# A change to a kernel

A Trainium2 kernel in raw Bass. Each change is traced through the code before it is run; then its result is given, and at the end why.

## The inputs

From the reference program:

~~~python
kernel_name = 'mk_flamingo_gated_d1_seqx_r2_ee2f4d'
~~~

The reference program's inputs, by name, type and shape:

~~~text
x: float32 [2, 2048, 512]
ctx_1024: float32 [2, 77, 512]
g_xattn: float32 [1]
g_ffn: float32 [1]
L0_xattn_Wq: float32 [512, 512]
L0_xattn_bq: float32 [512]
L0_xattn_Wk: float32 [512, 512]
L0_xattn_bk: float32 [512]
L0_xattn_Wv: float32 [512, 512]
L0_xattn_bv: float32 [512]
L0_xattn_Wo: float32 [512, 512]
L0_xattn_bo: float32 [512]
L0_ffn_w1: float32 [2048, 512]
L0_ffn_b1: float32 [2048]
L0_ffn_w2: float32 [512, 2048]
L0_ffn_b2: float32 [512]
~~~

## The kernel

This version passes the check below. Parts that the changes do not touch are left out, as marked.

~~~python
from contextlib import ExitStack
import concourse.bass as bass
from concourse import mybir
F32 = mybir.dt.float32
F32R = mybir.dt.float32r
BF16 = mybir.dt.bfloat16
INT8 = mybir.dt.int8
ALU = mybir.AluOpType
ACT = mybir.ActivationFunctionType
AX = mybir.AxisListType
P = 128
D = 512
KD = D // P
HEADS = 16
DK = D // HEADS
B = 2
S = 2048
NK = 77
F = 2048
MF = F // P
CH = 512
TT = CH // P
NT = B * S // P
NC = B * S // CH
PAIRS = HEADS // 2
GROUPS = HEADS // 4
# ... lines 27 to 29 left out
EPS = 1e-5
# ... lines 31 to 37 left out
def idle_turns(nc, sh, bank, n):
    for _ in range(n):
        nc.tensor.transpose(sh.ps[:, bank, 0:P], sh.ident[:], sh.ident[:])
def program(nc, x, x_t, ctx_t, wq_t, wk_t, wv_t, wo_t, bq, bk, bv, bo, w1_t, b1, w2_t, b2, g_xattn, g_ffn,
            eye, group_ones, out):
    with ExitStack() as whole:
        def keep(name, shape, dt=F32):
            return whole.enter_context(nc.sbuf_tensor(name, shape, dt))
        def sem(name):
            return whole.enter_context(nc.semaphore(name))
        sh = Shared()
        sh.x1 = keep("x1", [P, NT, D])
        sh.w1_i8 = keep("w1_i8", [P, KD, F], INT8)
        sh.ident = keep("ident", [P, P])
        sh.b1 = keep("b1_sb", [P, MF])
        sh.gate = keep("gate", [P, 2])
        sh.mean2 = keep("mean2", [P, NT])
        sh.rstd2 = keep("rstd2", [P, NT])
        sh.amax2 = keep("amax2", [P, NT])
        sh.sw1 = keep("sw1", [P, 1])
        sh.sw2 = keep("sw2", [P, 1])
        sh.x1_out = sem("x1_out")
        sh.h_in = [[sem(f"h_in{s}_{q}") for q in range(MF // MQ)] for s in range(2)]
        sh.h_in_kept = [[sem(f"h_in_kept{s}_{q}") for q in range(MF // MQ)] for s in range(2)]
        sh.x1_in = [sem(f"x1_in{s}") for s in range(2)]
        sh.ps = whole.enter_context(nc.psum_tensor("ps", [P, 8, 512], F32))
        sh.x1_dram = nc.dram_tensor("x1_dram", [NC, P, TT, D], F32, kind="Internal").ap()
        sh.h_dram = nc.dram_tensor("h_dram", [NC - KEPT, P, MF, CH], F32, kind="Internal").ap()
        with ExitStack() as early:
            sh.w1_q = early.enter_context(nc.sbuf_tensor("w1_q", [P, KD, F], BF16))
        with ExitStack() as attn:
            def sb(name, shape, dt=F32):
                return attn.enter_context(nc.sbuf_tensor(name, shape, dt))
            sh.wq_hi = sb("wq_hi", [P, KD, D], F32R)
            sh.wq_lo = sb("wq_lo", [P, KD, D], F32R)
            sh.wo_hi = sb("wo_hi", [P, KD, D], F32R)
            sh.wo_lo = sb("wo_lo", [P, KD, D], F32R)
            sh.k_t1 = sb("k_t1", [P, GROUPS, NK])
            sh.k_hi = sb("k_hi", [P, HEADS, NK], F32R)
            sh.k_lo = sb("k_lo", [P, GROUPS, NK], F32R)
# ... lines 78 to 84 stand in the diff
                      g_ffn, eye, group_ones)
        with ExitStack() as mlp:
# ... lines 87 to 91 left out
            sh.hmax = mlp.enter_context(nc.sbuf_tensor("hmax", [P, NC // 2 * MF + 1], F32))
            hidden(nc, sem, sh, w2_t, b2)
            output(nc, sem, sh, out)
def attention(nc, sem, sh, x, x_t, ctx_t, wq_t, wk_t, wv_t, wo_t, bq, bk, bv, bo, w1_t, b1, g_xattn, g_ffn,
              eye, group_ones):
    ps, x1, prob, v = sh.ps, sh.x1, sh.prob, sh.v
    k_hi, k_lo, wq_hi, wq_lo, wo_hi, wo_lo = sh.k_hi, sh.k_lo, sh.wq_hi, sh.wq_lo, sh.wo_hi, sh.wo_lo
    x_v = x.rearrange("(c t p) d -> c p t d", p=P, t=TT)
    xt_v = x_t.rearrange("(k p) (c n) -> k c p n", p=P, n=CH)
    LAST = NC - 1
    with ExitStack() as own:
        def sb(name, shape, dt=F32):
            return own.enter_context(nc.sbuf_tensor(name, shape, dt))
        st1 = sb("st1", [P, TT, 6])
        mv1 = sb("mv1", [P, TT, 2])
# ... lines 107 to 112 stand in the diff
        xt_lo = sb("xt_lo", [P, KD, CH], F32R)
        q_hi = sb("q_hi", [P, KD, CH], F32R)
        q_lo = sb("q_lo", [P, KD, CH], F32R)
# ... lines 116 to 121 left out
        rsum_g = sb("rsum_g", [P, CH])
# ... lines 123 to 128 left out
        bk_sb = sb("bk_sb", [P, KD])
# ... lines 130 to 133 left out
        RAW_T = 2 * TT
        W1_T = NT - KD * F // D
        wq_raw = prob[:, 2:4, :].rearrange("p s n -> p (s n)").rearrange("p (k n) -> p k n", k=KD)
        wo_raw = sh.w1_i8[:, :, :].rearrange("p k f -> p (k f)").bitcast(F32).rearrange("p (k n) -> p k n", k=KD)
        wk_raw = x1[:, RAW_T:RAW_T + KD, :]
        wv_raw = x1[:, RAW_T + KD:RAW_T + 2 * KD, :]
        w1_raw = flat_x1[:, W1_T * D:].rearrange("p (k f) -> p k f", k=KD)
# ... lines 141 to 147 stand in the diff
        x0_in = [sem(f"x0_in{t}") for t in range(TT)]
        k_in = sem("k_in")
        wq_in = [sem(f"wq_in{k}") for k in range(KD)]
        v_in = sem("v_in")
        wo_in = sem("wo_in")
# ... lines 153 to 158 stand in the diff
        prob_padded = sem("prob_padded")
        k_mm = sem("k_mm")
        k_biased = sem("k_biased")
        k_kept = sem("k_kept")
        v_mm = sem("v_mm")
        v_on = sem("v_on")
# ... lines 165 to 171 stand in the diff
        gates_on = sem("gates_on")
# ... lines 173 to 177 left out
        w1_narrow = sem("w1_narrow")
# ... lines 179 to 181 left out
        k_split_hi = sem("k_split_hi")
        k_split = sem("k_split")
        ln1_stats = sem("ln1_stats")
# ... lines 185 to 192 stand in the diff
        q_scaled = sem("q_scaled")
        xt_hi_on = sem("xt_hi_on")
        xt_lo_on = sem("xt_lo_on")
        q_mm = sem("q_mm")
        q_hi_on = sem("q_hi_on")
        q_lo_on = sem("q_lo_on")
# ... lines 199 to 202 left out
        s_mm = sem("s_mm")
# ... lines 204 to 227 left out
        ln2_mean = sem("ln2_mean")
# ... lines 229 to 236 stand in the diff
            if c == LAST - 1 and t == 3:
                return BC
            return W0 if t % 2 == 0 else W1
# ... lines 240 to 254 stand in the diff
                def as_row(a):
                    return a.rearrange("(o d) -> o d", o=1)
                def slices(a):
                    return a.rearrange("(k p) n -> p k n", p=P)
                def load_x(c):
                    if c >= 2:
                        sp.wait_ge(x_in, 16 * (c - 1))
                    if c * TT >= W1_T:
# ... lines 263 to 273 stand in the diff
                    sp.wait_ge(x1_on, TT * c + TT)
# ... lines 275 to 295 stand in the diff
                load_xt(1, 3)
                sp.wait_ge(k_biased, GROUPS)
                sp.wait_ge(v_on, B)
# ... lines 299 to 312 left out
                store_x1(LAST)
# ... lines 314 to 359 stand in the diff
                    pe.wait_ge(q_hi_on, KD * c + m + 1)
# ... lines 361 to 368 left out
                    mm.then_inc(smax_mm, 1)
# ... lines 370 to 378 stand in the diff
                        mm = nc.tensor.transpose(ps[:, BC, t * P:(t + 1) * P], neg_max[:, t, :], sh.ident[:])
# ... lines 380 to 432 left out
                def project_out(c, t, begin, end):
# ... lines 434 to 436 left out
                    for j in range(begin, end):
# ... lines 438 to 442 left out
                        mm = nc.tensor.matmul(ps[:, bank, :], a[:, k, t * P:(t + 1) * P], w[:, k, :],
                                              start=(j == 0), stop=(j == len(terms) - 1))
                    if end == len(terms):
# ... lines 446 to 494 stand in the diff
                    project_q(i, 1)
                    if batch(i) != batch(i - 1):
                        pe.wait_ge(k_split_hi, 4 * batch(i) + 4)
# ... lines 498 to 542 left out
                def last_steps():
# ... lines 544 to 559 left out
                    for u in range(2 * TT - 1):
                        if u >= TT:
                            pe.wait_ge(x1_on, TT * LAST + u - TT + 1)
                        for k in range(KD):
# ... lines 564 to 579 stand in the diff
            @block.scalar
            def _(act):
                def split_k(b):
                    if b:
                        act.wait_ge(s_mm, PAIRS * (NC // B))
                        act.wait_ge(k_split, b)
                        act.wait_ge(k_kept, 1)
                        src = sh.k_t1[:, :, :]
                    else:
                        act.wait_ge(k_biased, GROUPS)
                        act.wait_ge(k_zeroed, 1)
                        src = k_t[:, :, 0:NK]
# ... lines 592 to 617 stand in the diff
                    nc.scalar.copy(neg_max_t[:, :], ps[:, BC, :]).then_inc(nmt_on, 1)
                def exponentials(c, p):
                    act.wait_ge(s_mm, PAIRS * c + p + 1)
# ... lines 621 to 649 left out
                def centre2(c, t):
# ... lines 651 to 653 left out
                    nc.scalar.activation(cen[:], x1[:, n_, :], ACT.Identity, bias=mv2[:, t, 0:1],
                                         scale=-1.0).then_inc(ln2_cen, 1)
                def round_w1(k):
                    act.wait_ge(w1max_on, KD + 3)
# ... lines 658 to 680 stand in the diff
                    xt_high(1, 1)
# ... lines 682 to 685 left out
                    exponentials(0, 5)
# ... lines 687 to 692 stand in the diff
                def step(i):
# ... lines 694 to 734 left out
                def last_steps():
# ... lines 736 to 746 left out
                    for t in range(TT):
# ... lines 748 to 788 stand in the diff
                        nc.vector.bn_stats(st1[:, t, :], x1[:, c * TT + t, :]).then_inc(ln1_stats, 1)
                    dve.wait_ge(ln1_ve, rstd_value(c) - 1)
                    for t in range(TT):
                        dve.wait_ge(ln1_stats, TT * c + t + 1)
                        nc.vector.bn_aggr(mv1[:, t, :], st1[:, t, :]).then_inc(ln1_aggr, 1)
                def first_stats(t):
                    dve.wait_ge(x0_in[t], 16)
                    nc.vector.bn_stats(st1[:, t, :], x1[:, t, :]).then_inc(ln1_stats, 1)
# ... lines 797 to 826 stand in the diff
                    if m == 0:
                        dve.wait_ge(nmt_mm, c)
                    nc.vector.tensor_reduce(neg_max[:, :, :].rearrange("p t (r j) -> p t r j", j=DK)[:, :, :, m],
                                            ps[:, 0:TT, 0:4 * NK].rearrange("p t (h n) -> p t h n", n=NK),
                                            AX.X, ALU.max, negate=True).then_inc(smax_on, 1)
# ... lines 832 to 891 left out
                def w1_scale():
# ... lines 893 to 895 left out
                    nc.vector.tensor_scalar(sh.sw1[:], wmax[:, 1:2], MIN_RANGE, 1.0 / QP, ALU.max,
                                            ALU.mult).then_inc(sw1_on, 1)
# ... lines 898 to 920 stand in the diff
                    nc.vector.tensor_scalar(sh.bo_gate[:], sh.bo_gate[:], sh.gate[:, 0:1], None,
                                            ALU.mult).then_inc(bog_on, 1)
# ... lines 923 to 925 left out
                def step(i):
# ... lines 927 to 932 left out
                    q_scale(i, 1)
                    token_max(i, 0)
# ... lines 935 to 942 stand in the diff
                    q_low(i, 3)
                    token_max(i, 3)
# ... lines 945 to 971 left out
                def last_steps():
# ... lines 973 to 984 left out
                    for t in range(TT):
# ... lines 986 to 988 left out
                        if t:
# ... lines 990 to 1022 stand in the diff
                last_steps()
            @block.gpsimd
            def _(pool):
                def rstd_1(c):
# ... lines 1027 to 1040 stand in the diff
                    pool.wait_ge(ln2_aggr, TT * c + TT)
                    nc.gpsimd.tensor_tensor(ve2[:], mv2[:, :, 1], eps_t[:], ALU.add).then_inc(ln2_ve, 1)
                    nc.gpsimd.tensor_copy(sh.mean2[:, cols], mv2[:, :, 0]).then_inc(ln2_mean, 1)
# ... lines 1044 to 1058 left out
                def c_low(c, g):
                    pool.wait_ge(c_hi_on, GROUPS * c + g + 1)
                    hi, lo = c_parts(c)
                    nc.gpsimd.tensor_tensor(lo[:, g, :], c_sb[:, g, :], hi[:, g, :].bitcast(F32),
# ... lines 1063 to 1094 stand in the diff
                        add_bias(0, t)
                    xt_low(1, 2)
                    xt_low(1, 3)
                    for t in range(TT):
                        add_bias(1, t)
                    rstd_1(2)
# ... lines 1101 to 1106 stand in the diff
                        for t in range(TT):
# ... lines 1108 to 1131 left out
                def last_steps():
                    for g in range(GROUPS):
# ... lines 1134 to 1152 stand in the diff
                last_steps()
def hidden(nc, sem, sh, w2_t, b2):
    ps, x1, hmax, x1_out = sh.ps, sh.x1, sh.hmax, sh.x1_out
    NJ = NC // 2
    PT = 2 * TT
    RING = 4
# ... lines 1159 to 1164 left out
        def sb(name, shape, dt=F32):
            return own.enter_context(nc.sbuf_tensor(name, shape, dt))
# ... lines 1167 to 1212 left out
        def first_bank(m):
            return (4, 6, 0)[m] if m < 3 else 2 * (m % 2)
# ... lines 1215 to 1243 left out
                def transposes(n, u):
                    pe.wait_ge(xq_on, n - PT + 1)
                    if isinstance(n, int) and n == PT:
                        pe.wait_ge(ident_b_on, 1)
                        pe.wait_ge(h_on, 1)
                    if not isinstance(n, int) or n >= PT + 2:
                        pe.wait_ge(xqt_on, n - PT - 1)
                    bank = ps[:, T0 if u % 2 == 0 else T1, 0:256].bitcast(BF16)
                    for k in range(KD):
                        mm = nc.tensor.transpose(bank[:, k * P:(k + 1) * P], xq[:, u % YS, k * P:(k + 1) * P],
                                                 ident_b[:])
                    mm.then_inc(xqt_mm, 1)
# ... lines 1256 to 1456 left out
    ps, w2_q, h_sb, xo, x1_in = sh.ps, sh.w2_q, sh.h_sb, sh.xo, sh.x1_in
# ... lines 1458 to 1462 left out
        def sb(name, shape, dt=F32):
            return own.enter_context(nc.sbuf_tensor(name, shape, dt))
# ... lines 1465 to 1621 left out
    group_ones = np.zeros((P, GROUPS, DK), np.float32)
    for g in range(GROUPS):
        group_ones[:NK, g, g::GROUPS] = 1.0
    data = {
        "x": np.asarray(x).reshape(B * S, D), "x_t": t(np.asarray(x).reshape(B * S, D)), "ctx_t": t(np.asarray(ctx_1024).reshape(B * NK, D)),
        "wq_t": t(L0_xattn_Wq), "wk_t": t(L0_xattn_Wk), "wv_t": t(L0_xattn_Wv), "wo_t": t(L0_xattn_Wo),
        "bq": columns(L0_xattn_bq), "bk": columns(L0_xattn_bk), "bv": np.asarray(L0_xattn_bv),
        "bo": np.asarray(L0_xattn_bo), "w1_t": t(L0_ffn_w1), "b1": columns(L0_ffn_b1), "w2_t": t(L0_ffn_w2),
        "b2": np.asarray(L0_ffn_b2), "g_xattn": np.asarray(g_xattn), "g_ffn": np.asarray(g_ffn),
# ... lines 1631 to 1640 left out
~~~

## The check

Each version is built for the chip and then run in the instruction-level simulator with its race detector on. The run must end, and the outputs must be finite and agree with the reference within bounds. A version can fail by a data race, a semaphore race, a deadlock, NaN or inf, wrong values, a read of memory that it has not written, or a refusal by the build. The simulator fills memory that was never written with NaN and refuses most reads of bytes that still belong to an earlier tile. The race detector takes semaphore waits and drains, with what follows from them, as order. Queue order serves between TensorE's matmuls and transposes, except in the row-tile case below; on another engine it does not order a compute instruction's write after an earlier compute instruction's read, whatever the distance. It also counts as data races, when nothing orders them, two engines on one PSUM bank and 32-partition quadrant, reads included; two matmuls from different row tiles of one tiling mode into one bank and quadrant; and two Pool instructions in which different Q7 cores both read or both write the same 16 partitions, the cores being counted from each operand's start partition. A wait on an engine's compute instruction covers its earlier compute instructions. Most reads of SBUF or PSUM bytes last written under another tensor's name are refused, padding included.

## Change 1, to the kernel above

~~~diff
--- before.py
+++ after.py
@@ -78,7 +78,7 @@
             sh.v = sb("v", [P, B, D])
             sh.bq = sb("bq_sb", [P, KD])
             sh.bo_gate = sb("bo_gate", [P, D])
-            sh.pick = sb("pick", [P, GROUPS + 2], F32R)
+            sh.pick = sb("pick", [P, GROUPS], F32R)
             sh.ones_g = sb("ones_g", [P, GROUPS, DK])
             sh.prob = sb("prob", [P, SLOTS, 2 * CH])
             attention(nc, sem, sh, x, x_t, ctx_t, wq_t, wk_t, wv_t, wo_t, bq, bk, bv, bo, w1_t, b1, g_xattn,
@@ -107,6 +107,7 @@
         ve1 = sb("ve1", [P, TT])
         rstd1 = sb("rstd1", [P, TT])
         minus_half = sb("minus_half", [P, TT])
+        mean_w = sb("mean_w", [P, 1])
         xr = sb("xr", [P, 2, D])
         row = sb("row", [P, CH])
         xt_hi = sb("xt_hi", [P, KD, CH], F32R)
@@ -141,7 +142,7 @@
         ctx_sb = flat_c[:, 0:KD * B * NK].rearrange("p (k n) -> p k n", k=KD)
         k_t = flat_c[:, 2 * CH:2 * CH + GROUPS * B * NK].rearrange("p (m n) -> p m n", m=GROUPS)
         bv_sb = rsum
-        wq_mean = rsum_g
+        xt0_raw = x1[:, W1_T:W1_T + KD, :]
         rec_t = rsum_g[:, 0:TT * 4 * GROUPS].rearrange("p (t r g) -> p t r g", t=TT, r=4)
         W0, W1, BC, BS = 4, 5, 6, 7
         ident_in = sem("ident_in")
@@ -153,6 +154,8 @@
         w1_in = sem("w1_in")
         late_in = sem("late_in")
         idents_on = sem("idents_on")
+        mean_w_on = sem("mean_w_on")
+        xt0_in = [sem(f"xt0_in{k}") for k in range(KD)]
         k_zeroed = sem("k_zeroed")
         max_zeroed = sem("max_zeroed")
         v_padded = sem("v_padded")
@@ -165,7 +168,6 @@
         w_hi_on = sem("w_hi_on")
         w_lo_on = sem("w_lo_on")
         wmean_mm = sem("wmean_mm")
-        wmean_on = sem("wmean_on")
         wc_on = sem("wc_on")
         wc_hi_on = sem("wc_hi_on")
         wc_lo_on = sem("wc_lo_on")
@@ -185,8 +187,6 @@
         ln1_aggr = sem("ln1_aggr")
         ln1_ve = sem("ln1_ve")
         ln1_rstd = sem("ln1_rstd")
-        xn_on = sem("xn_on")
-        xt_mm = sem("xt_mm")
         xr_in = [sem(f"xr_in{s}") for s in range(2)]
         row_mm = sem("row_mm")
         row_on = sem("row_on")
@@ -229,8 +229,9 @@
         normal_on = sem("normal_on")
         def batch(c):
             return c // (NC // B)
-        def first_bank(t):
-            return (W0, W1, BC, BS)[t]
+        def q_bank(c, m):
+            return W0 + m if c == 0 else (W0 if m % 2 == 0 else W1)
+        MEAN_BANK, ROW0_BANK = 3, 2
         def out_bank(c, t):
             if c == LAST:
                 return t
@@ -240,15 +241,17 @@
         def c_parts(c):
             return (xt_hi, xt_lo) if c == LAST else (c_hi, c_lo)
         def row_bank(n):
-            return BS if n == 1 else BC
+            return (ROW0_BANK, W0)[n] if n < 2 else BC
         def rec_wide(g):
             return rsum if g % 2 == 0 else row
         def rstd_value(c):
-            return c + 2
+            return c + 1
+        def xt_tile(n, k):
+            return xr[:, k % 2, :] if n else xt0_raw[:, k, :]
         def xr_value(n, k):
             return 16 * (2 * (n - 1) + k // 2 + 1)
         def scaled_count(c, m):
-            return KD * (c - 1) + m + 1
+            return KD * c + m + 1
         with nc.Block() as block:
             @block.sync
             def _(sp):
@@ -263,11 +266,9 @@
                         sp.wait_ge(w1_narrow, c - W1_T // TT + 1)
                     sp.dma_start(x1[:, c * TT:(c + 1) * TT, :], x_v[c]).then_inc(x_in, 16)
                 def load_xt(n, k):
-                    if n == 1 and k < 2:
-                        sp.wait_ge(xt_mm, TT)
-                    elif k < 2:
+                    if n >= 2 and k < 2:
                         sp.wait_ge(xt_lo_on, KD * (n - 1) + k + 3)
-                    else:
+                    elif k >= 2:
                         sp.wait_ge(xt_lo_on, KD * n + k - 1)
                     sp.dma_start(xr[:, k % 2, :], xt_v[k, n]).then_inc(xr_in[k % 2], 16)
                 def store_x1(c):
@@ -275,21 +276,25 @@
                     if c:
                         sp.wait_ge(x1_out, 16 * c)
                     sp.dma_start(sh.x1_dram[c], x1[:, c * TT:(c + 1) * TT, :]).then_inc(x1_out, 16)
+                for k in (0, 2):
+                    sp.dma_start(wq_raw[:, k, :], slices(wq_t)[:, k, :]).then_inc(wq_in[k], 16)
                 sp.dma_start(sh.ident[:], eye).then_inc(ident_in, 16)
-                for t in range(TT):
+                for k in (0, 2):
+                    sp.dma_start(xt0_raw[:, k, :], xt_v[k, 0]).then_inc(xt0_in[k], 16)
+                for t in (0, 2):
                     sp.dma_start(x1[:, t, :], x_v[0][:, t, :]).then_inc(x0_in[t], 16)
-                for k in range(KD):
-                    sp.dma_start(wq_raw[:, k, :], slices(wq_t)[:, k, :]).then_inc(wq_in[k], 16)
-                load_x(1)
+                sp.dma_start(wk_raw[:, 0:2, :], slices(wk_t)[:, 0:2, :]).then_inc(k_in, 16)
+                sp.dma_start(wv_raw, slices(wv_t)).then_inc(v_in, 16)
+                sp.dma_start(bv_sb[:], as_row(bv).to_broadcast([P, D])).then_inc(v_in, 16)
+                sp.dma_start(sh.ones_g[:], group_ones).then_inc(v_in, 16)
                 sp.dma_start(sh.gate[:, 0:1], as_row(g_xattn).to_broadcast([P, 1])).then_inc(wo_in, 16)
                 sp.dma_start(sh.gate[:, 1:2], as_row(g_ffn).to_broadcast([P, 1])).then_inc(wo_in, 16)
                 sp.dma_start(wo_raw, slices(wo_t)).then_inc(wo_in, 16)
+                load_x(1)
                 sp.dma_start(sh.bo_gate[:], as_row(bo).to_broadcast([P, D])).then_inc(wo_in, 16)
-                sp.dma_start(wv_raw, slices(wv_t)).then_inc(v_in, 16)
-                sp.dma_start(bv_sb[:], as_row(bv).to_broadcast([P, D])).then_inc(v_in, 16)
-                sp.dma_start(sh.ones_g[:], group_ones).then_inc(v_in, 16)
                 load_xt(1, 0)
                 load_xt(1, 1)
+                sp.wait_ge(xt_lo_on, KD)
                 sp.dma_start(w1_raw, w1_t.rearrange("(k p) f -> p k f", p=P)).then_inc(w1_in, 16)
                 sp.dma_start(sh.b1[:], b1).then_inc(late_in, 16)
                 load_xt(1, 2)
@@ -314,46 +319,53 @@
                 sp.wait_ge(late_in, 16)
             @block.tensor
             def _(pe):
-                def transposes(t):
-                    pe.wait_ge(xn_on, t + 1)
-                    for k in range(KD):
-                        mm = nc.tensor.transpose(ps[:, first_bank(t), k * P:(k + 1) * P],
-                                                 xr[:, t % 2, k * P:(k + 1) * P], sh.ident[:])
-                    mm.then_inc(xt_mm, 1)
                 def row_turn(n):
                     pe.wait_ge(ln1_rstd, rstd_value(n))
                     if n >= 2:
                         pe.wait_ge(c_on, GROUPS * (n - 1))
+                    elif n == 1:
+                        pe.wait_ge(v_on, 1)
                     for t in range(TT):
                         mm = nc.tensor.transpose(ps[:, row_bank(n), t * P:(t + 1) * P],
                                                  rstd1[:, t:t + 1].to_broadcast([P, P]), sh.ident[:])
                     mm.then_inc(row_mm, 1)
                 def weight_means():
-                    pe.wait_ge(w_lo_on, KD)
-                    pe.wait_ge(idents_on, 5)
-                    terms = [(w, k) for w in (wq_hi, wq_lo) for k in range(KD)]
-                    for j, (w, k) in enumerate(terms):
-                        mm = nc.tensor.matmul(ps[:, BC, :], sh.pick[:, GROUPS:GROUPS + 1].to_broadcast([P, P]),
-                                              w[:, k, :], start=(j == 0), stop=(j == len(terms) - 1))
+                    pe.wait_ge(mean_w_on, 1)
+                    for k in range(KD):
+                        pe.wait_ge(wq_in[k], 16)
+                        mm = nc.tensor.matmul(ps[:, MEAN_BANK, :], mean_w[:].to_broadcast([P, P]), wq_raw[:, k, :],
+                                              start=(k == 0), stop=(k == KD - 1))
                     mm.then_inc(wmean_mm, 1)
+                def first_q(m, ks):
+                    for k in ks:
+                        for w, r in ((wq_hi, xt_hi), (wq_hi, xt_lo), (wq_lo, xt_hi)):
+                            if m == 0 and r is xt_hi and w is wq_hi:
+                                pe.wait_ge(wc_hi_on, k + 1)
+                                pe.wait_ge(xt_hi_on, k + 1)
+                            if m == 0 and r is xt_lo:
+                                pe.wait_ge(xt_lo_on, k + 1)
+                            if m == 0 and w is wq_lo:
+                                pe.wait_ge(wc_lo_on, k + 1)
+                            mm = nc.tensor.matmul(ps[:, q_bank(0, m), :], w[:, k, m * P:(m + 1) * P], r[:, k, :],
+                                                  start=(k == 0 and w is wq_hi and r is xt_hi),
+                                                  stop=(k == KD - 1 and w is wq_lo))
+                    if KD - 1 in ks:
+                        mm.then_inc(q_mm, 1)
                 def project_q(c, m):
                     if m >= 2:
                         pe.wait_ge(q_lo_on, KD * c + m - 1)
                     elif c >= 2:
                         pe.wait_ge(x1_on, TT * (c - 2) + m + 1)
-                    elif c == 1:
-                        pe.wait_ge(q_lo_on, m + 3)
+                    elif m == 0:
+                        pe.wait_ge(row_on, 2)
+                    else:
+                        pe.wait_ge(v_on, B)
                     terms = [(w, r, k) for k in range(KD) for w, r in ((wq_hi, xt_hi), (wq_hi, xt_lo),
                                                                        (wq_lo, xt_hi))]
                     for j, (w, r, k) in enumerate(terms):
                         if m == 0 and w is wq_hi and r is xt_hi:
-                            if c == 0:
-                                pe.wait_ge(w_hi_on, k + 1)
-                            else:
-                                pe.wait_ge(xt_lo_on, KD * c + k + 1)
-                        if c == 0 and m == 0 and w is wq_lo:
-                            pe.wait_ge(w_lo_on, k + 1)
-                        mm = nc.tensor.matmul(ps[:, W0 if m % 2 == 0 else W1, :], w[:, k, m * P:(m + 1) * P],
+                            pe.wait_ge(xt_lo_on, KD * c + k + 1)
+                        mm = nc.tensor.matmul(ps[:, q_bank(c, m), :], w[:, k, m * P:(m + 1) * P],
                                               r[:, k, :], start=(j == 0), stop=(j == len(terms) - 1))
                     mm.then_inc(q_mm, 1)
                 def scores_by_token(c, m):
@@ -370,9 +382,9 @@
                 def transpose_max(c):
                     pe.wait_ge(smax_on, KD * c + KD)
                     if c == 0:
-                        pe.wait_ge(v_on, 1)
+                        pe.wait_ge(q_lo_on, KD)
                     elif c < LAST:
-                        pe.wait_ge(row_on, c + 1)
+                        pe.wait_ge(row_on, c + 2)
                     else:
                         pe.wait_ge(c_on, GROUPS * c)
                     for t in range(TT):
@@ -446,49 +458,55 @@
                         mm.then_inc(o_mm, 1)
                 def project_v(b, ks):
                     pe.wait_ge(v_in, 48)
+                    pe.wait_ge(q_lo_on, b + 1)
                     for k in ks:
-                        mm = nc.tensor.matmul(ps[0:NK, BC + b, :], ctx_sb[:, k, b * NK:(b + 1) * NK],
+                        mm = nc.tensor.matmul(ps[0:NK, W0 + b, :], ctx_sb[:, k, b * NK:(b + 1) * NK],
                                               wv_raw[:, k, :], start=(k == 0), stop=(k == KD - 1))
                     if KD - 1 in ks:
                         mm.then_inc(v_mm, 1)
                 def project_k(m):
-                    pe.wait_ge(k_in, 64)
+                    pe.wait_ge(k_in, 80)
+                    bank, at = divmod(m, 3)
                     for k in range(KD):
-                        mm = nc.tensor.matmul(ps[:, m, 0:B * NK], wk_raw[:, k, m * P:(m + 1) * P], ctx_sb[:, k, :],
-                                              start=(k == 0), stop=(k == KD - 1))
+                        mm = nc.tensor.matmul(ps[:, bank, at * B * NK:(at + 1) * B * NK], wk_raw[:, k, m * P:(m + 1) * P],
+                                              ctx_sb[:, k, :], start=(k == 0), stop=(k == KD - 1))
                     mm.then_inc(k_mm, 1)
                 ALL = 3 * KD
                 def first_step():
-                    pe.wait_ge(xt_lo_on, TT)
-                    project_q(0, 0)
-                    weight_means()
-                    project_q(0, 1)
-                    pe.wait_ge(k_split, 1)
+                    for k in range(2):
+                        for m in range(KD):
+                            first_q(m, [k])
+                    first_q(0, [2])
+                    for m in range(GROUPS):
+                        project_k(m)
+                    first_q(0, [3])
+                    row_turn(0)
+                    first_q(1, [2, 3])
+                    first_q(2, [2, 3])
+                    first_q(3, [2, 3])
+                    pe.wait_ge(k_split_hi, 4)
                     scores_by_token(0, 0)
-                    project_q(0, 2)
+                    project_v(0, range(KD // 4))
                     scores_by_token(0, 1)
-                    row_turn(1)
-                    project_q(0, 3)
+                    project_v(0, range(KD // 4, KD))
                     scores_by_token(0, 2)
-                    pe.wait_ge(wmean_on, 1)
-                    project_v(0, range(KD))
+                    project_v(1, range(KD // 2))
                     scores_by_token(0, 3)
-                    pe.wait_ge(row_on, 1)
-                    project_v(1, range(KD // 2))
                     transpose_max(0)
                     pe.wait_ge(idents_on, 4)
+                    pe.wait_ge(k_split, 1)
                     scores_by_key(0, 0)
                     project_v(1, range(KD // 2, KD))
                     pe.wait_ge(prob_padded, 1)
-                    pe.wait_ge(v_on, B)
+                    pe.wait_ge(v_on, 1)
                     for g in range(1, GROUPS):
                         scores_by_key(0, g)
                         values(0, g - 1)
                         sums(0, g - 1)
+                        if g == 2:
+                            row_turn(1)
                 def step(i):
                     older = i >= 2
-                    if i == 1:
-                        pe.wait_ge(wc_lo_on, KD)
                     project_q(i, 0)
                     values(i - 1, GROUPS - 1)
                     sums(i - 1, GROUPS - 1)
@@ -564,16 +582,11 @@
                             nc.tensor.transpose(ps[:, (u + TT) % 8, k * P:(k + 1) * P], x1[:, u, k * P:(k + 1) * P],
                                                 sh.ident[:])
                 pe.wait_ge(ident_in, 16)
-                idle_turns(nc, sh, BS, 30)
-                transposes(0)
-                transposes(1)
-                project_k(0)
-                transposes(2)
-                transposes(3)
-                for m in range(1, GROUPS):
-                    project_k(m)
+                idle_turns(nc, sh, BS, 12)
+                weight_means()
+                idle_turns(nc, sh, BS, 12)
                 first_step()
-                pe.wait_ge(w_lo_on, 2 * KD)
+                pe.wait_ge(w_lo_on, KD)
                 for i in range(1, NC):
                     step(i)
                 last_steps()
@@ -592,26 +605,24 @@
                     for r in range(4):
                         hi = k_hi[DK * r:DK * (r + 1), :, :].rearrange("p (g r) n -> p g r n", r=4)[:, :, r, :]
                         nc.scalar.copy(hi, src[DK * r:DK * (r + 1)]).then_inc(k_split_hi, 1)
-                def first_high(t):
-                    act.wait_ge(xt_mm, t + 1)
-                    nc.scalar.copy(xt_hi[:, :, t * P:(t + 1) * P],
-                                   ps[:, first_bank(t), :].rearrange("p (k n) -> p k n", k=KD)
-                                   ).then_inc(xt_hi_on, 1)
+                def centred_high(k):
+                    act.wait_ge(wc_on, k + 1)
+                    nc.scalar.copy(wq_hi[:, k, :], wq_raw[:, k, :]).then_inc(wc_hi_on, 1)
                 def row_copy(n):
-                    act.wait_ge(row_mm, n)
-                    if n >= 2:
+                    act.wait_ge(row_mm, n + 1)
+                    if n:
                         act.wait_ge(q_scaled, scaled_count(n - 1, KD - 1))
                     nc.scalar.copy(row[:], ps[:, row_bank(n), :]).then_inc(row_on, 1)
                 def xt_high(n, k):
-                    act.wait_ge(q_mm, KD * n)
-                    act.wait_ge(xr_in[k % 2], xr_value(n, k))
-                    nc.scalar.copy(xt_hi[:, k, :], xr[:, k % 2, :]).then_inc(xt_hi_on, 1)
+                    if n:
+                        act.wait_ge(q_mm, KD * n)
+                        act.wait_ge(xr_in[k % 2], xr_value(n, k))
+                    else:
+                        act.wait_ge(xt0_in[k], 16)
+                    nc.scalar.copy(xt_hi[:, k, :], xt_tile(n, k)).then_inc(xt_hi_on, 1)
                 def q_high(c, m):
-                    if c:
-                        act.wait_ge(q_scaled, scaled_count(c, m))
-                    else:
-                        act.wait_ge(q_mm, m + 1)
-                    nc.scalar.activation(q_hi[:, m, :], ps[:, W0 if m % 2 == 0 else W1, :], ACT.Identity,
+                    act.wait_ge(q_scaled, scaled_count(c, m))
+                    nc.scalar.activation(q_hi[:, m, :], ps[:, q_bank(c, m), :], ACT.Identity,
                                          bias=sh.bq[:, m:m + 1]).then_inc(q_hi_on, 1)
                 def max_row(c):
                     act.wait_ge(nmt_mm, c + 1)
@@ -658,23 +669,23 @@
                     nc.scalar.activation(w1_raw[:, k, :], w1_raw[:, k, :], ACT.Copy, bias=MAGIC,
                                          scale=wmax[:, 2:3]).then_inc(w1_rounded, 1)
                 def first_step():
-                    for m in range(KD):
-                        q_high(0, m)
-                        act.wait_ge(wo_in, 64)
-                        if m == 0:
-                            nc.scalar.activation(sh.gate[:], sh.gate[:], ACT.Tanh).then_inc(gates_on, 1)
-                        nc.scalar.copy(wo_hi[:, m, :], wo_raw[:, m, :]).then_inc(w_hi_on, 1)
-                        if m == 2:
-                            row_copy(1)
-                        if m == 0:
-                            act.wait_ge(wmean_mm, 1)
-                            nc.scalar.activation(wq_mean[:], ps[:, BC, :], ACT.Copy,
-                                                 scale=1.0 / D).then_inc(wmean_on, 1)
                     for k in range(KD):
-                        act.wait_ge(q_mm, KD)
-                        act.wait_ge(wc_on, k + 1)
-                        nc.scalar.copy(wq_hi[:, k, :], wq_raw[:, k, :]).then_inc(wc_hi_on, 1)
+                        xt_high(0, k)
+                        centred_high(k)
+                    row_copy(0)
+                    split_k(0)
+                    q_high(0, 0)
+                    q_high(0, 1)
+                    act.wait_ge(wo_in, 64)
+                    nc.scalar.activation(sh.gate[:], sh.gate[:], ACT.Tanh).then_inc(gates_on, 1)
+                    nc.scalar.copy(wo_hi[:, 0, :], wo_raw[:, 0, :]).then_inc(w_hi_on, 1)
+                    q_high(0, 2)
+                    nc.scalar.copy(wo_hi[:, 1, :], wo_raw[:, 1, :]).then_inc(w_hi_on, 1)
+                    q_high(0, 3)
+                    for k in range(2, KD):
+                        nc.scalar.copy(wo_hi[:, k, :], wo_raw[:, k, :]).then_inc(w_hi_on, 1)
                     max_row(0)
+                    act.wait_ge(prob_padded, 1)
                     exponentials(0, 0)
                     exponentials(0, 1)
                     xt_high(1, 0)
@@ -687,6 +698,7 @@
                     c_copy(0, 1)
                     exponentials(0, 6)
                     exponentials(0, 7)
+                    row_copy(1)
                     xt_high(1, 2)
                     xt_high(1, 3)
                     c_copy(0, 2)
@@ -748,41 +760,33 @@
                         act.wait_ge(ln2_aggr, TT * LAST + t + 1)
                         nc.scalar.activation(c_sb[:, t, :], x1[:, TT * LAST + t, :], ACT.Identity,
                                              bias=mv2[:, t, 0:1], scale=-1.0).then_inc(tail_cen, 1)
-                nc.scalar.dma_start(wk_raw, wk_t.rearrange("(k p) n -> p k n", p=P)).then_inc(k_in, 16)
-                nc.scalar.dma_start(ctx_sb, ctx_t.rearrange("(k p) n -> p k n", p=P)).then_inc(k_in, 16)
+                def slices(a):
+                    return a.rearrange("(k p) n -> p k n", p=P)
+                for k in (1, 3):
+                    nc.scalar.dma_start(wq_raw[:, k, :], slices(wq_t)[:, k, :]).then_inc(wq_in[k], 16)
+                for k in (1, 3):
+                    nc.scalar.dma_start(xt0_raw[:, k, :], xt_v[k, 0]).then_inc(xt0_in[k], 16)
                 nc.scalar.dma_start(bk_sb[:], bk).then_inc(k_in, 16)
                 nc.scalar.dma_start(sh.bq[:], bq).then_inc(k_in, 16)
-                for t in range(TT):
-                    first_high(t)
-                for k in range(KD):
-                    act.wait_ge(wq_in[k], 16)
-                    nc.scalar.copy(wq_hi[:, k, :], wq_raw[:, k, :]).then_inc(w_hi_on, 1)
-                split_k(0)
-                act.wait_ge(prob_padded, 1)
+                for t in (1, 3):
+                    nc.scalar.dma_start(x1[:, t, :], x_v[0][:, t, :]).then_inc(x0_in[t], 16)
+                nc.scalar.dma_start(ctx_sb, slices(ctx_t)).then_inc(k_in, 16)
+                nc.scalar.dma_start(wk_raw[:, 2:4, :], slices(wk_t)[:, 2:4, :]).then_inc(k_in, 16)
                 first_step()
                 for i in range(1, NC):
                     step(i)
                 last_steps()
             @block.vector
             def _(dve):
-                def split_k(b):
-                    if b:
-                        dve.wait_ge(s_mm, PAIRS * (NC // B))
-                    src = sh.k_t1[:, :, :] if b else k_t[:, :, 0:NK]
-                    for r in range(4):
-                        dve.wait_ge(k_split_hi, 4 * b + r + 1)
-                        q = slice(DK * r, DK * (r + 1))
-                        hi = k_hi[q, :, :].bitcast(F32).rearrange("p (g r) n -> p g r n", r=4)[:, :, r, :]
-                        last = nc.vector.tensor_tensor(k_lo[q, :, :], src[q], hi, ALU.subtract)
-                    last.then_inc(k_split, 1)
-                def split_wq(k):
-                    dve.wait_ge(w_hi_on, k + 1)
+                def centre_wq(k):
+                    if k == 0:
+                        dve.wait_ge(wmean_mm, 1)
+                    nc.vector.tensor_tensor(wq_raw[:, k, :], wq_raw[:, k, :], ps[:, MEAN_BANK, :],
+                                            ALU.subtract).then_inc(wc_on, 1)
+                def centred_low(k):
+                    dve.wait_ge(wc_hi_on, k + 1)
                     nc.vector.tensor_tensor(wq_lo[:, k, :], wq_raw[:, k, :], wq_hi[:, k, :].bitcast(F32),
-                                            ALU.subtract).then_inc(w_lo_on, 1)
-                def split_wo(k):
-                    dve.wait_ge(w_hi_on, KD + k + 1)
-                    nc.vector.tensor_tensor(wo_lo[:, k, :], wo_raw[:, k, :], wo_hi[:, k, :].bitcast(F32),
-                                            ALU.subtract).then_inc(w_lo_on, 1)
+                                            ALU.subtract).then_inc(wc_lo_on, 1)
                 def stats1(c):
                     dve.wait_ge(x_in, 16 * c)
                     for t in range(TT):
@@ -797,30 +801,19 @@
                 def first_mean(t):
                     dve.wait_ge(ln1_stats, t + 1)
                     nc.vector.bn_aggr(mv1[:, t, :], st1[:, t, :]).then_inc(ln1_aggr, 1)
-                def normalize1(t):
-                    dve.wait_ge(ln1_rstd, t // 2 + 1)
-                    if t >= 2:
-                        dve.wait_ge(xt_mm, t - 1)
-                    nc.vector.tensor_scalar(xr[:, t % 2, :], x1[:, t, :], mv1[:, t, 0:1], rstd1[:, t:t + 1],
-                                            ALU.subtract, ALU.mult).then_inc(xn_on, 1)
-                def first_low(t):
-                    dve.wait_ge(xt_hi_on, t + 1)
-                    cols = slice(t * P, (t + 1) * P)
-                    nc.vector.tensor_tensor(xt_lo[:, :, cols], ps[:, first_bank(t), :].rearrange("p (k n) -> p k n", k=KD),
-                                            xt_hi[:, :, cols].bitcast(F32), ALU.subtract).then_inc(xt_lo_on, 1)
                 def q_scale(c, m):
                     dve.wait_ge(q_mm, KD * c + m + 1)
-                    dve.wait_ge(row_on, c)
-                    bank = ps[:, W0 if m % 2 == 0 else W1, :]
+                    dve.wait_ge(row_on, c + 1)
+                    bank = ps[:, q_bank(c, m), :]
                     nc.vector.tensor_tensor(bank, bank, row[:], ALU.mult).then_inc(q_scaled, 1)
                 def q_low(c, m):
                     dve.wait_ge(q_hi_on, KD * c + m + 1)
-                    nc.vector.scalar_tensor_tensor(q_lo[:, m, :], ps[:, W0 if m % 2 == 0 else W1, :],
+                    nc.vector.scalar_tensor_tensor(q_lo[:, m, :], ps[:, q_bank(c, m), :],
                                                    sh.bq[:, m:m + 1], q_hi[:, m, :].bitcast(F32), ALU.add,
                                                    ALU.subtract).then_inc(q_lo_on, 1)
                 def add_bv(b):
                     dve.wait_ge(v_mm, b + 1)
-                    nc.vector.tensor_tensor(v[0:NK, b, :], ps[0:NK, BC + b, :], bv_sb[0:NK, :], ALU.add
+                    nc.vector.tensor_tensor(v[0:NK, b, :], ps[0:NK, W0 + b, :], bv_sb[0:NK, :], ALU.add
                                             ).then_inc(v_on, 1)
                 def token_max(c, m):
                     dve.wait_ge(smax_mm, KD * c + m + 1)
@@ -898,23 +891,18 @@
                     dve.wait_ge(sw1_on, 1)
                     nc.vector.reciprocal(wmax[:, 2:3], sh.sw1[:]).then_inc(w1max_on, 1)
                 def first_step():
+                    q_scale(0, 0)
                     q_low(0, 0)
-                    stats1(1)
                     dve.wait_ge(max_zeroed, 1)
-                    token_max(0, 0)
-                    q_low(0, 1)
-                    split_wo(0)
-                    token_max(0, 1)
-                    q_low(0, 2)
-                    split_wo(1)
-                    token_max(0, 2)
-                    q_low(0, 3)
+                    for m in range(1, KD):
+                        q_scale(0, m)
+                        token_max(0, m - 1)
+                        q_low(0, m)
+                    token_max(0, 3)
                     dve.wait_ge(v_padded, 1)
                     dve.wait_ge(v_in, 48)
-                    split_wo(2)
                     add_bv(0)
-                    token_max(0, 3)
-                    split_wo(3)
+                    stats1(1)
                     add_bv(1)
                     dve.wait_ge(wo_in, 64)
                     dve.wait_ge(gates_on, 1)
@@ -935,8 +923,6 @@
                     q_low(i, 1)
                     q_scale(i, 2)
                     token_max(i, 1)
-                    if batch(i) != batch(i - 1):
-                        split_k(batch(i))
                     q_low(i, 2)
                     q_scale(i, 3)
                     token_max(i, 2)
@@ -990,33 +976,28 @@
                             tail_amax(t - 1)
                     tail_amax(TT - 1)
                 nc.vector.memset(v[64:P, :, :], 0.0).then_inc(v_padded, 1)
-                nc.vector.memset(sh.pick[:, GROUPS:GROUPS + 2].bitcast(F32), 1.0).then_inc(idents_on, 1)
                 dve.wait_ge(ident_in, 16)
                 for r in range(4):
                     q = slice(DK * r, DK * (r + 1))
-                    nc.vector.tensor_copy(sh.pick[q, 0:GROUPS], sh.ident[q, DK * r:DK * r + GROUPS]).then_inc(idents_on, 1)
-                first_stats(0)
-                first_stats(1)
-                first_mean(0)
-                first_mean(1)
-                first_stats(2)
-                first_stats(3)
-                first_mean(2)
-                first_mean(3)
-                normalize1(0)
-                normalize1(1)
-                normalize1(2)
-                normalize1(3)
+                    nc.vector.tensor_copy(sh.pick[q, :], sh.ident[q, DK * r:DK * r + GROUPS]).then_inc(idents_on, 1)
+                centre_wq(0)
+                centre_wq(1)
+                centred_low(0)
+                centre_wq(2)
+                centred_low(1)
+                centre_wq(3)
+                centred_low(2)
+                centred_low(3)
                 for t in range(TT):
-                    first_low(t)
-                for k in range(KD):
-                    split_wq(k)
-                dve.wait_ge(k_in, 64)
+                    first_stats(t)
+                for t in range(TT):
+                    first_mean(t)
+                dve.wait_ge(k_in, 80)
+                dve.wait_ge(k_mm, GROUPS)
                 for m in range(GROUPS):
-                    dve.wait_ge(k_mm, m + 1)
-                    nc.vector.tensor_scalar(k_t[:, m, :], ps[:, m, 0:B * NK], bk_sb[:, m:m + 1], float(DK) ** -0.5,
+                    bank, at = divmod(m, 3)
+                    nc.vector.tensor_scalar(k_t[:, m, :], ps[:, bank, at * B * NK:(at + 1) * B * NK], bk_sb[:, m:m + 1], float(DK) ** -0.5,
                                             ALU.add, ALU.mult).then_inc(k_biased, 1)
-                split_k(0)
                 first_step()
                 for i in range(1, NC):
                     step(i)
@@ -1027,14 +1008,12 @@
                     pool.wait_ge(ln1_aggr, TT * c + TT)
                     nc.gpsimd.tensor_scalar(ve1[:], mv1[:, :, 1], EPS, 1.0, ALU.add, ALU.mult).then_inc(ln1_ve, 1)
                     pool.wait_ge(ln1_ve, rstd_value(c))
-                    if c == 1:
-                        pool.wait_ge(xn_on, TT)
-                    else:
-                        pool.wait_ge(row_mm, c - 1)
+                    if c:
+                        pool.wait_ge(row_mm, c)
                     nc.gpsimd.tensor_tensor(rstd1[:], ve1[:], minus_half[:], ALU.pow).then_inc(ln1_rstd, 1)
                 def xt_low(n, k):
                     pool.wait_ge(xt_hi_on, KD * n + k + 1)
-                    nc.gpsimd.tensor_tensor(xt_lo[:, k, :], xr[:, k % 2, :], xt_hi[:, k, :].bitcast(F32),
+                    nc.gpsimd.tensor_tensor(xt_lo[:, k, :], xt_tile(n, k), xt_hi[:, k, :].bitcast(F32),
                                             ALU.subtract).then_inc(xt_lo_on, 1)
                 def rstd_2(c):
                     cols = slice(c * TT, (c + 1) * TT)
@@ -1063,32 +1042,39 @@
                                             ALU.subtract).then_inc(c_lo_on, 1)
                 def narrow_w1(k):
                     if k == 0:
-                        pool.wait_ge(w_lo_on, 2 * KD)
+                        pool.wait_ge(w_lo_on, KD)
                     pool.wait_ge(w1_rounded, k + 1)
                     nc.gpsimd.tensor_scalar(sh.w1_i8[:, k, :], w1_raw[:, k, :], -MAGIC, 1.0, ALU.add,
                                             ALU.mult).then_inc(w1_narrow, 1)
                 def add_bias(c, t):
                     if c == 0:
                         pool.wait_ge(bog_on, 1)
-                        pool.wait_ge(xn_on, t + 1)
-                    else:
-                        pool.wait_ge(ln1_stats, TT * c + t + 1)
+                    pool.wait_ge(ln1_stats, TT * c + t + 1)
                     xa = x1[:, c * TT + t, :]
                     nc.gpsimd.tensor_tensor(xa, xa, sh.bo_gate[:], ALU.add).then_inc(xg_on, 1)
+                def split_k(b):
+                    if b:
+                        pool.wait_ge(s_mm, PAIRS * (NC // B))
+                    src = sh.k_t1[:, :, :] if b else k_t[:, :, 0:NK]
+                    for r in range(4):
+                        pool.wait_ge(k_split_hi, 4 * b + r + 1)
+                        q = slice(DK * r, DK * (r + 1))
+                        hi = k_hi[q, :, :].bitcast(F32).rearrange("p (g r) n -> p g r n", r=4)[:, :, r, :]
+                        last = nc.gpsimd.tensor_tensor(k_lo[q, :, :], src[q], hi, ALU.subtract)
+                    last.then_inc(k_split, 1)
+                def split_wo(k):
+                    pool.wait_ge(w_hi_on, k + 1)
+                    nc.gpsimd.tensor_tensor(wo_lo[:, k, :], wo_raw[:, k, :], wo_hi[:, k, :].bitcast(F32),
+                                            ALU.subtract).then_inc(w_lo_on, 1)
                 def first_step():
-                    pool.wait_ge(k_biased, GROUPS)
+                    for k in range(KD):
+                        xt_low(0, k)
+                    rstd_1(0)
+                    split_k(0)
                     nc.gpsimd.tensor_copy(sh.k_t1[:], k_t[:, :, NK:B * NK]).then_inc(k_kept, 1)
-                    pool.wait_ge(w_lo_on, KD)
-                    pool.wait_ge(wmean_on, 1)
                     for k in range(KD):
-                        nc.gpsimd.tensor_tensor(wq_raw[:, k, :], wq_raw[:, k, :], wq_mean[:],
-                                                ALU.subtract).then_inc(wc_on, 1)
-                        if k == 0:
-                            rstd_1(1)
-                    for k in range(KD):
-                        pool.wait_ge(wc_hi_on, k + 1)
-                        nc.gpsimd.tensor_tensor(wq_lo[:, k, :], wq_raw[:, k, :], wq_hi[:, k, :].bitcast(F32),
-                                                ALU.subtract).then_inc(wc_lo_on, 1)
+                        split_wo(k)
+                    rstd_1(1)
                     xt_low(1, 0)
                     xt_low(1, 1)
                     for t in range(TT):
@@ -1101,6 +1087,8 @@
                 def step(i):
                     n = i + 1
                     nxt = n < NC
+                    if batch(i) != batch(i - 1):
+                        split_k(batch(i))
                     if i == 2:
                         narrow_w1(0)
                     if nxt and i >= 2:
@@ -1134,19 +1122,15 @@
                         c_low(LAST, g)
                     rstd_2(LAST - 1)
                     rstd_2(LAST)
+                nc.gpsimd.memset(mean_w[:], 1.0 / D).then_inc(mean_w_on, 1)
                 nc.gpsimd.memset(minus_half[:], -0.5).then_inc(half_set, 1)
                 nc.gpsimd.memset(eps_t[:], EPS).then_inc(half_set, 1)
                 pool.wait_ge(half_set, 2)
+                nc.gpsimd.memset(k_hi[:, :, :].bitcast(F32), 0.0).then_inc(k_zeroed, 1)
+                pool.wait_ge(k_zeroed, 1)
                 nc.gpsimd.memset(prob[64:P, 0:2, :], 0.0).then_inc(prob_padded, 1)
                 pool.wait_ge(prob_padded, 1)
-                nc.gpsimd.memset(k_hi[:, :, :].bitcast(F32), 0.0).then_inc(k_zeroed, 1)
                 nc.gpsimd.memset(neg_max[:, :, :], 0.0).then_inc(max_zeroed, 1)
-                for p in range(2):
-                    t2 = slice(2 * p, 2 * p + 2)
-                    pool.wait_ge(ln1_aggr, 2 * p + 2)
-                    nc.gpsimd.tensor_scalar(ve1[:, t2], mv1[:, t2, 1], EPS, 1.0, ALU.add, ALU.mult).then_inc(ln1_ve, 1)
-                    pool.wait_ge(ln1_ve, p + 1)
-                    nc.gpsimd.tensor_tensor(rstd1[:, t2], ve1[:, t2], minus_half[:, t2], ALU.pow).then_inc(ln1_rstd, 1)
                 first_step()
                 for i in range(1, NC):
                     step(i)
~~~

### Trace

1. Hunks in order.
- `pick` shrinks to GROUPS columns; new `mean_w` [P,1].
- `wq_mean` goes; `xt0_raw` aliases x1 tiles W1_T..W1_T+3.
- Semaphores: `mean_w_on`, `xt0_in[k]` added; `wmean_on`, `xn_on`, `xt_mm` removed.
- `q_bank`, MEAN_BANK=3, ROW0_BANK=2, `row_bank`, `rstd_value`, `scaled_count` renumbered.
- Sync queue: loads reordered; w1 load waits on `xt_lo_on`.
- PE: `weight_means` on raw wq, new `first_q`, K packed into banks 0 and 1, V into W0+b, new `first_step`.
- ACT: `centred_high`, `xt_high(0,k)`, `row_copy(0)`, DMA issues.
- DVE: `centre_wq`, `centred_low`, `q_scale(0,m)`; `split_k` and `split_wo` leave.
- Pool: gains `split_k` and `split_wo`, `rstd_1(0)`, memsets reordered.

2. Numbers. KD=4, TT=4, NT=32, RAW_T=8, W1_T=32-16=16. `xt0_raw` is tiles 16..19, which equals `w1_raw[:,0,:]`. The w1 DMA waits `xt_lo_on >= 4`; `xt_low(0,3)` waits `xt_hi_on >= 4`, so the ACT and Pool reads of `xt0_raw` are both done before the overwrite. The name is x1 throughout.

3. Weight centring. PE reads `wq_raw[:,k]` after `wq_in[k]`, writes bank 3, and increments `wmean_mm` on the last matmul. `centre_wq(0)` waits on it, which covers the four DMAs and the PE reads for every later `centre_wq`. Each `centre_wq(k)` touches its own slice and has one PSUM input. `centred_high` waits `wc_on >= k+1` and `centred_low` waits `wc_hi_on >= k+1`, so the same-engine read of `wq_raw` is ordered through ACT. `mean_w` is fp32 like `wq_raw` and is ordered by `mean_w_on`. Centring chunk 0 by weights is the scheme that later chunks already rely on: (x - mean)·W equals x·(W - column mean).

4. PSUM in PE `first_step`. Q of chunk 0 uses banks 4..7, one group per bank. Bank 7 earlier holds the idle transposes, same queue, and the group's start overwrites. K: B*NK=154, so m=0..2 take columns 0..461 of bank 0 and m=3 takes bank 1. Each group closes before the next starts, and the Trainium skill, PSUM page, states that a first matmul clears bits, not data. DVE waits `k_mm >= 4` before any read, so no PE write shares the bank. `row_turn(0)` writes bank 2 after `ln1_rstd >= 1`.

5. Can `scores_by_token(0,0)` overwrite banks 0..3 too early? It follows `k_split_hi >= 4`. ACT `split_k(0)` waits `k_biased >= 4`, covering the DVE reads of banks 0, 1 and the earlier ones of bank 3, and it follows `row_copy(0)`, covering bank 2. No reader is left.

6. V banks. `project_v(b)` waits `q_lo_on >= b+1`, the last reader of bank 4+b. `range(KD // 4)` is k=0, then k=1..3. `row_turn(1)` writes bank 4 after `v_on >= 1`. `project_q(1,0)` waits `row_on >= 2` and `project_q(1,1)` waits `v_on >= 2`. `transpose_max(0)` writes bank 6 after `q_lo_on >= 4`, which also frees bank 7. The bodies of `scores_by_key`, `values` and `sums` are left out.

7. Counts. `k_in`: one sync DMA plus four ACT DMAs give 80. `v_in` is 48, `wo_in` is 64. `w_hi_on` and `w_lo_on` now count only wo, 1..4. `row_on` and `row_mm` gain n=0, so `c+1`, `c+2` and `n+1` agree. `rstd_1(c)` waits `row_mm >= c`, freeing `rstd1`. `stats1(1)` waits `ln1_ve >= 1` before rewriting `mv1`. `load_xt(1,2)` waits `xt_lo_on >= 5`, which is `xt_low(1,0)`, the reader of slot 0.

8. Two DMAs on `x_in`: `load_x(2)` waits `x_in >= 16`, as before. Does `stats1(1)` rewrite `st1` safely? `first_mean(3)` read it on the same engine. `q_scale(0,0)` waits `row_on >= 1`, which chains through `row_mm`, `ln1_rstd` and `ln1_aggr >= 4`, so the read is covered.

9. Deadlock check on the first step. Pool: `xt_low(0,k)` needs `xt_high(0,k)`, behind `centred_high(k-1)`, behind `centre_wq`; all precede. `row_copy(0)` needs `rstd_1(0)`, which needs `first_mean`, reached after `centred_low(3)`. PE passes `first_q(0,[3])` before `row_turn(0)`. DVE `q_scale(0,m)` needs `q_mm`, all issued before the scores. `add_bv(0)` needs `v_mm >= 1`, issued before `scores_by_token(0,2)`. `add_bv(1)` needs the second half of V, after `scores_by_key(0,0)`, which needs `k_split` from Pool, done early. `row_turn(1)` needs `rstd_1(1)`, behind `stats1(1)` (before `add_bv(1)`) and `split_wo(3)` (ACT copies before `max_row(0)`). `row_copy(1)` follows the last exponentials, and g==2 precedes g==3 on PE. No cycle appears.

10. Pool `split_k(0)`. Operands start at partitions 0, 32, 64, 96 with 32 partitions each; output and both inputs share the start, all in SBUF. The check counts cores "from each operand's start partition". Read that way, every r uses cores 0 and 1, on disjoint partition ranges, so the four subtractions share no 16 partitions with each other.

11. The neighbour after it: `tensor_copy(sh.k_t1[:], k_t[:, :, NK:B * NK])` spans partitions 0..127, with no wait before it. Its data is ready, since `k_split_hi` implies `k_biased >= 4`. Does it conflict with the r=1..3 subtractions? For r=3, partitions 96..111 of `k_t` are read by core 0; the copy reads those partitions with core 6. The check names two Pool instructions in which different cores "both read or both write the same 16 partitions". No `pool.wait_ge(k_split, 1)` lies between them. The columns differ (0..76 against 77..153), but the rule is stated by partitions, not bytes. The Trainium skill, GPSIMD Engine Reference, warns that consecutive Pool instructions are not a barrier between cores.

12. Support from the neighbouring code: `memset(prob[64:P, ...])` starts at partition 64 and is followed by `pool.wait_ge(prob_padded, 1)`, and the diff adds `pool.wait_ge(k_zeroed, 1)` before it. These waits guard exactly this pattern on unrelated tensors. The new `split_k` has no such guard after it: the copy and `split_wo(0)`, full-partition reads and writes, follow. `split_wo(0)` waits only on `w_hi_on`, whose ACT copy does not depend on `k_split`.

13. Before `split_k(0)`: `rstd_1(0)` ends with the pow write to `rstd1`; `k_split_hi` follows `row_copy(0)`, `row_mm` and `ln1_rstd`, so that side is ordered. For `split_k(1)` in step 4 the neighbours are partly left out.

14. Weighing. Counts, banks and the `xt0_raw` alias close. The open fault is the unordered pair of step 11: offset-start Pool subtractions followed directly by a full-partition Pool copy, on every schedule and early in the run. A possible build refusal of a float32r output on Pool is countered by `xt_low`, which writes float32r `xt_lo` there. The forecast is a data race between Q7 cores.

Verdict before the run: it fails with a data race (chance of passing: 17 in 100).

### Result

The version failed with a data race.

~~~text
RaceCondition: Serialization hazard (Pool instruction with Q7 core 0 reading SBUF partitions 32-47 then Pool instruction with Q7 core 2 reading SBUF partitions 32-47): the earlier instruction is Pool instruction #19 and engine Pool is only synchronized with Pool instructions through #17 when the current instruction issues; two Q7 cores both reading, or both writing, the same 16 SBUF partitions at the same time can corrupt data and hang the Pool engine (seen on trn2 hardware). Make the Pool engine wait for the earlier instruction's completion before it issues the current one.
Earlier instruction:
I-4079 :  PL TensorTensor wait:S[k_split_hi]>=2 out=[dt.float32r@k_lo_set+9856:[[308, 32], [1, 308]]] in=[dt.float32@c_sb_set+66560:[[2048, 32], [154, 4], [1, 77]], dt.float32@k_hi_set+39501:[[1232, 32], [308, 4], [1, 77]]] op=AluOpType.subtract 
Current instruction:
I-4084 :  PL TensorCopy out=[dt.float32@k_t1_set:[[308, 128], [1, 308]]] in=[dt.float32@c_sb_set+1101:[[2048, 128], [154, 4], [1, 77]]]  update:S[k_kept]++1
~~~

## Trying a fix

Step 11 found it: #19 is the `r=1` subtraction, core 0 on partitions 32-47; the `k_t1` copy uses core 2 there. Pool must wait for `k_split` after each split. `split_k(1)` likely has the mirror hazard before it, so a marker on `mean_w_on` orders earlier Pool work.

~~~diff
--- before.py
+++ after.py
@@ -1056,4 +1056,6 @@
                     if b:
                         pool.wait_ge(s_mm, PAIRS * (NC // B))
+                        nc.gpsimd.memset(mean_w[:], 1.0 / D).then_inc(mean_w_on, 1)
+                        pool.wait_ge(mean_w_on, 2)
                     src = sh.k_t1[:, :, :] if b else k_t[:, :, 0:NK]
                     for r in range(4):
@@ -1063,4 +1065,5 @@
                         last = nc.gpsimd.tensor_tensor(k_lo[q, :, :], src[q], hi, ALU.subtract)
                     last.then_inc(k_split, 1)
+                    pool.wait_ge(k_split, b + 1)
                 def split_wo(k):
                     pool.wait_ge(w_hi_on, k + 1)
~~~

The wait on `k_split >= b + 1` covers all four subtractions before any full-partition Pool work. At batch 1 the marker's wait covers all earlier Pool instructions; `s_mm` puts its rewrite of `mean_w` after the PE's read. Both waits are for Pool's own issued work, so they close no cycle. The left-out steps, and the moved `row_copy(1)` against `rec_wide`, may still hide a second fault. Chance of passing: 73 in 100.

The patched version passed the check.

The pass confirms that the wait on `k_split` cures the reported fault, though the patched version was not run on a chip. No run tested the marker alone: whether `split_k(1)` needs it rests on left-out lines of `step`. If it does not, the marker only adds order. The splits stay on Pool; given up is overlap between Q7 cores across the split's borders, before it at batch 1 and after it at both batches.

## Why change 1 failed

The rule comes from the check and the message: two different Q7 cores may not both read, or both write, the same 16 partitions unordered, whatever the columns. In the passing kernel the subtractions ran on VectorE, so Pool had no such pair. A wait on the last subtraction covers the earlier ones, which is real order.

The message says such a pair can corrupt data and hang Pool on trn2.

The trace in hindsight. The forecast of the trace was right, and step 11 decided it. It illustrated r=3; the message names r=1, the same fault met first. Steps 5 and 6 rested on the left-out bodies of the score functions, and step 13 on left-out neighbours of `split_k(1)`, where a further pair is possible but was not shown by a run. The second pair, of step 12 with `split_wo(0)`, is closed in the patched version by the same `k_split` wait. The pass settles the float32r build doubt and, for the simulator, the counts, banks and deadlock check.

To carry over. When partition-sliced operations that start at a non-zero partition are moved onto Pool, check the Pool instructions before and after them: where two of them both read or both write the same 16 partitions on different Q7 cores, counted from each operand's start partition, a wait that covers the earlier one, directly or through other engines, or an explicit drain on Pool must stand between them, even for two reads of different columns.
